# A change to a kernel

A Trainium2 kernel in raw Bass for eight cores. Each change is traced through the code before it is run; then its result is given, and at the end why.

## The inputs

From the reference program:

~~~python
kernel_name = 'mk_sandwich_d1_jaxref_1024_bd904d'
def setup_inputs(seed: int = 0):
    np.random.seed(seed)
    _w = jnp.asarray
    def _L0_attn_setup():
        import jax, jax.numpy as jnp
        import numpy as np
        B, N, E = (2, 2048, 1024)
        H, D = (16, 64)
        BASE = 10000.0
        EPS = 1e-05
        def _lrpe(x, offset=0):
            x = jax.nn.silu(x)
            b, n, h, d = x.shape
            inv_freq = BASE ** (-(jnp.arange(d // 2, dtype=jnp.float32) * 2.0) / d)
            pos = jnp.arange(n, dtype=jnp.float32) + offset
            ang = pos[:, None] * inv_freq[None, :]
            cos = jnp.cos(ang)[None, :, None, :].astype(x.dtype)
            sin = jnp.sin(ang)[None, :, None, :].astype(x.dtype)
            x1, x2 = (x[..., :d // 2], x[..., d // 2:])
            return jnp.concatenate([x1 * cos - x2 * sin, x1 * sin + x2 * cos], axis=-1)
        key = jax.random.key(seed)
        ks = jax.random.split(key, 8)
        std = 0.02
        return {'x': jax.random.normal(ks[0], (B, N, E), dtype=jnp.float32), 'Wq': jax.random.normal(ks[1], (E, E), dtype=jnp.float32) * std, 'Wk': jax.random.normal(ks[2], (E, E), dtype=jnp.float32) * std, 'Wv': jax.random.normal(ks[3], (E, E), dtype=jnp.float32) * std, 'Wo': jax.random.normal(ks[4], (E, E), dtype=jnp.float32) * std, 'Wg1': jax.random.normal(ks[5], (E, D), dtype=jnp.float32) * std, 'Wg2': jax.random.normal(ks[6], (D, E), dtype=jnp.float32) * std, 'gamma': jnp.ones((E,), dtype=jnp.float32), 'beta': jnp.zeros((E,), dtype=jnp.float32)}
    _L0_attn_in = _L0_attn_setup()
    def _L0_ffn_setup():
        import jax, jax.numpy as jnp
        import numpy as np
        B, F, D, H, E, K = (4, 2048, 1024, 2048, 8, 2)
        key = jax.random.key(seed)
        ks = jax.random.split(key, 9)
        sc = lambda k, shape, fan_in: jax.random.normal(k, shape, jnp.float32) * fan_in ** (-0.5)
        return {'x': jax.random.normal(ks[0], (B, F, D), jnp.float32), 'rw1': sc(ks[1], (D, D), D), 'rb1': jnp.zeros((D,), jnp.float32), 'rw2': sc(ks[2], (D, E), D), 'rb2': jnp.zeros((E,), jnp.float32), 'ew1': sc(ks[3], (E, D, H), D), 'eb1': jnp.zeros((E, H), jnp.float32), 'ew2': sc(ks[4], (E, H, D), H), 'eb2': jnp.zeros((E, D), jnp.float32)}
    _L0_ffn_in = _L0_ffn_setup()
    _d = {
        "L0_attn_x": _L0_attn_in["x"],
        "L0_attn_Wq": _L0_attn_in["Wq"],
        "L0_attn_Wk": _L0_attn_in["Wk"],
        "L0_attn_Wv": _L0_attn_in["Wv"],
        "L0_attn_Wo": _L0_attn_in["Wo"],
        "L0_attn_Wg1": _L0_attn_in["Wg1"],
        "L0_attn_Wg2": _L0_attn_in["Wg2"],
        "L0_attn_gamma": _L0_attn_in["gamma"],
        "L0_attn_beta": _L0_attn_in["beta"],
        "L0_ffn_rw1": _L0_ffn_in["rw1"],
        "L0_ffn_rb1": _L0_ffn_in["rb1"],
        "L0_ffn_rw2": _L0_ffn_in["rw2"],
        "L0_ffn_rb2": _L0_ffn_in["rb2"],
        "L0_ffn_ew1": _L0_ffn_in["ew1"],
        "L0_ffn_eb1": _L0_ffn_in["eb1"],
        "L0_ffn_ew2": _L0_ffn_in["ew2"],
        "L0_ffn_eb2": _L0_ffn_in["eb2"],
    }
    _x0 = _d["L0_attn_x"]
    _d["L0_attn_x"] = jax.random.normal(jax.random.fold_in(jax.random.key(seed), 1), (8, 4096, 1024), dtype=_x0.dtype)
    del _x0
    return _d
~~~

## The kernel

This version passes the check below. Parts that the changes do not touch are left out, as marked.

~~~python
import numpy as np
import ml_dtypes
from contextlib import ExitStack
import concourse.bass as bass
import concourse.mybir as mybir
from concourse.bass_utils import run_bass_kernel_spmd
F32 = mybir.dt.float32
BF16 = mybir.dt.bfloat16
U32 = mybir.dt.uint32
AF = mybir.ActivationFunctionType
ALU = mybir.AluOpType
AX = mybir.AxisListType
NB, NTOK, E = 8, 4096, 1024
H, D = 16, 64
C = 128
NCH = NTOK // C
KT = E // 128
NEXP, DH = 8, 2048
KT2 = DH // 128
EPS = 1e-5
RBASE = 10000.0
UNIT = 128
TB = 2 * UNIT
NPAIR, NSINGLE = 32, 7
NBLK = NPAIR + NSINGLE
NEVEN = 20
FIRST1 = 25
NCOL = 2 * NEVEN
NPAD = TB
NROW = NEXP * NTOK + NBLK * TB
NIT = NCH + 3
GROUPS = [(4 * g, 4) for g in range(7)] + [(28, 3), (31, 1)]
NG = len(GROUPS)
NX = 7
NT = 3
NL = 8
NY = 12
SKIP = 4096
# ... lines 39 to 51 left out
class Steps:
    def __init__(self, eng, sem):
        self.eng, self.sem, self.n = eng, sem, 0
    def done(self, inst):
        inst.then_inc(self.sem, 1)
        self.n += 1
    def wait(self):
        self.eng.wait_ge(self.sem, self.n)
def transpose_order():
    uses = [("ln", 0)]
    for i in range(NIT):
        for kind, c in (("t", i - 3), ("o", i - 2), ("ln", i + 1), ("q", i), ("k", i)):
            if 0 <= c < NCH and (kind, c) != ("ln", 0):
                uses.append((kind, c))
    return {use: n + 1 for n, use in enumerate(uses)}
def group_of(c):
    return next(g for g, (first, n) in enumerate(GROUPS) if first <= c < first + n)
def r1_tiles(i):
    if i < 6:
        return None, ()
    if i >= NCH:
        return 6 + i - NCH, range(4 if i == NCH else 0, KT)
    m = (i - 6) % 4 * 2
    return (i - 6) // 4, (m, m + 1)
def logits_group(i):
    if i > NCH:
        return 6 + i - NCH - 1
    return (i - 10) // 4 if i >= 10 and (i - 10) % 4 == 0 else None
def ranks_group(i):
    return (i - 11) // 4 if i >= 11 and (i - 11) % 4 == 0 and i < NCH else None
def ranks_late(i):
    return 6 + i - NCH - 1 if i > NCH else None
def count(n, buffers):
    return len(range(n, NCH, buffers))
def halves(b):
    return (1,) if b >= FIRST1 and b % 2 == 1 else (0, 1)
def upto(b):
    return sum(len(halves(n)) for n in range(b))
def nth(b, j):
    return upto(b) + halves(b).index(j) + 1
def pairs_upto(b):
    return sum(len(halves(n)) == 2 for n in range(b))
def user_of(b, j):
    return b - 1 if j in halves(b - 1) else b - 2
def sums_of(b, j):
    return j if len(halves(b)) == 2 else 0
def same_parity(b):
    return sum(len(halves(n)) for n in range(b % 2, b + 1, 2))
TR = transpose_order()
def build():
    nc = bass.Bass("TRN2", target_bir_lowering=False)
    dt = nc.dram_tensor
    x = dt("x", [NTOK, E], F32, kind="ExternalInput")
    Wq = dt("Wq", [E, E], F32, kind="ExternalInput")
    Wk = dt("Wk", [E, E], F32, kind="ExternalInput")
    Wv = dt("Wv", [E, E], F32, kind="ExternalInput")
    Wo = dt("Wo", [E, E], F32, kind="ExternalInput")
    Wg1 = dt("Wg1", [E, D], F32, kind="ExternalInput")
    Wg2 = dt("Wg2", [D, E], F32, kind="ExternalInput")
    gamma_fm = dt("gamma_fm", [128, KT], F32, kind="ExternalInput")
    beta_fm = dt("beta_fm", [128, KT], F32, kind="ExternalInput")
    rw1 = dt("rw1", [E, E], F32, kind="ExternalInput")
    rb1_fm = dt("rb1_fm", [128, KT], F32, kind="ExternalInput")
    rw2 = dt("rw2", [E, NEXP], F32, kind="ExternalInput")
    rb2_b = dt("rb2_b", [128, NEXP], F32, kind="ExternalInput")
    ew1 = dt("ew1", [NEXP * 128, KT * DH], F32, kind="ExternalInput")
    eb1_rows = dt("eb1_rows", [NEXP * 128, KT2], F32, kind="ExternalInput")
    ew2 = dt("ew2", [NEXP * 128, KT2 * E], F32, kind="ExternalInput")
    eb2 = dt("eb2", [NEXP, E], F32, kind="ExternalInput")
    cosr = dt("cosr", [C, NCH * 32], F32, kind="ExternalInput")
    sinr = dt("sinr", [C, NCH * 32], F32, kind="ExternalInput")
    triu_in = dt("triu", [C, C], F32, kind="ExternalInput")
    ltri_in = dt("ltri", [C, C], F32, kind="ExternalInput")
    ident_in = dt("ident", [C, C], F32, kind="ExternalInput")
    out = dt("out", [NTOK, E], F32, kind="ExternalOutput")
    x1s = dt("x1s", [NTOK, E], F32, kind="Internal")
    ts_ = dt("ts", [NTOK + NPAD, E], BF16, kind="Internal")
    ys = dt("ys", [NTOK + NPAD, E], F32, kind="Internal")
    slots = dt("slots", [NROW, 3], F32, kind="Internal")
    w1s = dt("w1s", [NEXP * 128, KT * DH], BF16, kind="Internal")
    w2s = dt("w2s", [NEXP * 128, KT2 * E], BF16, kind="Internal")
    with ExitStack() as ctx:
        def sb(name, shape, d):
            return ctx.enter_context(nc.sbuf_tensor(name, shape, d))
        def ps(name, shape, d):
            return ctx.enter_context(nc.psum_tensor(name, shape, d))
        def sem(name):
            return ctx.enter_context(nc.semaphore(name))
        half = KT * DH
        wA = sb("wA", [128, 2 * half], BF16)
        wB = sb("wB", [128, 2 * half], BF16)
        w1b = [wA[:, 0:half], wB[:, 0:half]]
        w2b = [wA[:, half:2 * half], wB[:, half:2 * half]]
        def square(w, n):
            return w[:, n * KT * E:(n + 1) * KT * E].rearrange("p (k n) -> p k n", k=KT)
# ... lines 147 to 153 left out
        scr = sb("scr", [128, 33 * 1024 + 512], BF16)
        def carver():
            taken = [0]
            def take(n, d=BF16):
                o, m = taken[0], n * (2 if d == F32 else 1)
                taken[0] = o + m
                v = scr[:, o:o + m]
                return v.bitcast(F32) if d == F32 else v
            return take
# ... lines 163 to 184 left out
        used = [0]
        def temp(n, d=F32):
            o = used[0]
            m = n if d == F32 else n // 2
            used[0] = o + m
            return room[:, o:o + m] if d == F32 else room[:, o:o + m].bitcast(d)
        cmp = temp(NEXP * 32, BF16).rearrange("p (x i) -> p x i", x=NEXP)
        nn = temp(2 * NEXP).rearrange("p (a x) -> p a x", a=2)
        Sn = temp(NEXP)
        cum = temp(2 * NEXP).rearrange("p (a x) -> p a x", a=2)
        wgt = temp(2 * NEXP).rearrange("p (a x) -> p a x", a=2)
        m1, qq = temp(1), temp(1)
        G = temp(2 * NCOL * 8, BF16).rearrange("p (a c x) -> p a c x", a=2, x=8)
        Gn = temp(2 * NCOL * 8, BF16).rearrange("p (a c x) -> p a c x", a=2, x=8)
        es = temp(2 * NCOL).rearrange("p (a c) -> p a c", a=2)
        ss = temp(2 * NCOL).rearrange("p (a c) -> p a c", a=2)
        isS, bey, ee, vv, tt, same, wf = [temp(NCOL) for _ in range(7)]
        fS = temp(8)
        take = carver()
        xg = [take(2 * E).rearrange("p (a n) -> p a n", a=2) for _ in range(2)]
        xT = [take(KT * TB).rearrange("p (k t) -> p k t", k=KT) for _ in range(2)]
        hT = take(KT2 * TB).rearrange("p (k t) -> p k t", k=KT2)
        yo = take(2 * E, F32).rearrange("p (a n) -> p a n", a=2)
        eb2b = [take(E, F32) for _ in range(2)]
        x1x = take(5 * E, F32).rearrange("p (a n) -> p a n", a=5)
        take = carver()
# ... lines 211 to 213 left out
        def x1_of(c):
            if c < 24:
                return x1h[c // 8][:, c % 8, :], c // 8
            return (x1x[:, c - 24, :], 3) if c < 29 else (x1l[:, c - 29, :], 4)
# ... lines 218 to 254 left out
        rR = sb("rR", [128, NCOL], F32)
        oS = sb("oS", [128, 8], F32)
        pcol = sb("pcol", [128, 1], F32)
        ones8 = sb("ones8", [128, NEXP], F32)
        lidx = sb("lidx", [128, NCOL], U32)
        lidx1 = sb("lidx1", [128, 8], U32)
        eidx = sb("eidx", [128, NCOL], U32)
        bidx = sb("bidx", [128, NCOL], U32)
        widx = sb("widx", [128, NCOL], U32)
        lst = [sb(f"lst{i}", [128, 2, 3], F32) for i in range(NL)]
        eb1b = [sb(f"eb1b{i}", [128, KT2], F32) for i in range(4)]
        init = og[:, 0:768].rearrange("p (i c) -> p i c", c=3)
        zero = sb("zero", [128, E // 2], F32)
        zpad = rt
        pa = ps("pa", [128, 1024], F32)
        pb = ps("pb", [128, 1024], F32)
        pc = ps("pc", [128, 1024], F32)
        pT = ps("pT", [128, KT, C], BF16)
        pS = ps("pS", [128, 512], F32)
# ... lines 274 to 280 left out
        id_in, rw_in = sem("id_in"), sem("rw_in")
        misc_in = sem("misc_in")
        tab_in = sem("tab_in")
        x_in = [sem(f"x_in{n}") for n in range(NX)]
        x1_out = [sem(f"x1_out{n}") for n in range(NX)]
        t_out = [sem(f"t_out{n}") for n in range(NT)]
        y_zero = sem("y_zero")
        cast0_out = [sem("cast0_out0"), sem("cast0_out1")]
        cast_out = sem("cast_out")
        list_out, pad_out = sem("list_out"), sem("pad_out")
        slot_out = sem("slot_out")
        g_init, v_init = sem("g_init"), sem("v_init")
        v_step, g_step = sem("v_step"), sem("g_step")
        mv_done = [sem(f"mv_done{n}") for n in range(4)]
        rs_done = [sem(f"rs_done{n}") for n in range(4)]
        ln1_done, oln_done, t_done = sem("ln1_done"), sem("oln_done"), sem("t_done")
        tr_mm, tr_ev = sem("tr_mm"), sem("tr_ev")
        q_mm, k_mm, v_mm, g1_mm, g2_mm = [sem(n) for n in ("q_mm", "k_mm", "v_mm", "g1_mm", "g2_mm")]
        q_silu, k_silu, v_ev, g1_ev, th_done = [sem(n) for n in (
# ... lines 300 to 317 left out
        w1_in = [sem("w1_in0"), sem("w1_in1")]
        w2_in = [sem("w2_in0"), sem("w2_in1")]
        w1_pre, w2_pre = sem("w1_pre"), sem("w2_pre")
# ... lines 321 to 329 left out
        def prog_sync(e):
# ... lines 331 to 349 left out
            e.dma_start(ts_[NTOK:NTOK + NPAD, :].rearrange("(p a) n -> p (a n)", a=2), zb
                        ).then_inc(pad_out, 16)
            for a in range(2):
                e.dma_start(ys[NTOK + a * 128:NTOK + (a + 1) * 128, :], zpad).then_inc(pad_out, 16)
            e.wait_ge(v_init, 3)
            e.wait_ge(wv_in, 16)
            for c in range(4, NX):
                e.dma_start(xb[c], x[c * C:(c + 1) * C, :]).then_inc(x_in[c], 16)
            for i in range(NIT):
                c = i - 3
                if c >= 0:
                    e.wait_ge(t_done, c + 1)
                    e.dma_start(ts_[c * C:(c + 1) * C, :], tb[c % NT]).then_inc(t_out[c % NT], 16)
                c = i - 2
                if 0 <= c < NCH:
# ... lines 365 to 375 left out
                if i == NCH:
                    e.wait_ge(cast0_out[0], 16)
                    e.wait_ge(k_mm, NCH)
                    e.dma_start(w1b[0], w1s[0:128, :]).then_inc(w1_pre, 16)
                if i == NIT - 1:
                    e.wait_ge(cast0_out[1], 16)
                    e.wait_ge(v_mm, NCH)
                    e.wait_ge(ao_mm, NCH)
                    e.dma_start(w2b[0], w2s[0:128, :]).then_inc(w2_pre, 16)
            for n in range(NX):
                e.wait_ge(x1_out[n], 16 * count(n, NX))
            x1v = x1s[:, :].rearrange("(c p) n -> p c n", p=C)
            e.wait_ge(h_mm, KT2 * (NBLK - 1))
            e.dma_start(x1x, x1v[:, 24:29, :]).then_inc(x1_in[3], 16)
            e.dma_start(x1h[0], x1v[:, 0:8, :]).then_inc(x1_in[0], 16)
            e.wait_ge(o_mm, upto(NBLK - 1))
            e.dma_start(x1h[1], x1v[:, 8:16, :]).then_inc(x1_in[1], 16)
            e.wait_ge(h_mm, KT2 * NBLK)
            e.dma_start(x1h[2], x1v[:, 16:24, :]).then_inc(x1_in[2], 16)
            e.wait_ge(y_add[0], 16 * NBLK)
# ... lines 396 to 403 left out
        def prog_gpsimd(e):
            def load(dst, src, signal):
                e.dma_start(dst, src[:, :].rearrange("(k p) n -> p k n", p=128)
                            ).then_inc(signal, 16)
            e.dma_start(identbf[:, :], ident_in[:, :]).then_inc(id_in, 16)
            load(Wq_bf, Wq, wq_in)
# ... lines 410 to 418 left out
            def rstd(kind, n, eps, nmr):
                e.wait_ge(mv_done[kind], n)
                step.done(e.tensor_scalar(ve[:, kind, 1:2], mv[:, kind, 1:2], eps, None, ALU.add))
                step.done(e.tensor_scalar(ve[:, kind, 0:1], mv[:, kind, 0:1], -1.0, None, ALU.mult))
                step.wait()
                step.done(e.tensor_tensor(rs[:, kind, 0:1], ve[:, kind, 1:2], mhalf[:, :], ALU.pow))
                step.wait()
                e.tensor_tensor(nmr, ve[:, kind, 0:1], rs[:, kind, 0:1], ALU.mult
                                ).then_inc(rs_done[kind], 1)
            step.done(e.memset(mhalf[:, :], -0.5))
            step.wait()
            rstd(X, 1, EPS, rs[:, X, 1:2])
            iu = init.bitcast(U32)
# ... lines 432 to 458 left out
            def scatter(c):
                g = group_of(c)
                if c == 0:
                    e.wait_ge(list_out, 32)
                    e.wait_ge(g_init, 17)
                if c == GROUPS[g][0]:
                    e.wait_ge(ridx_done, g + 1)
                    e.wait_ge(pay_done, g + 1)
                for k in range(2):
                    e.indirect_dma_start(
                        slots[:, :], bass.IndirectOffsetOnAxis(ridx[:, c, k:k + 1], 0),
                        pay[:, c, k, :], None).then_inc(slot_out, 16)
            for i in range(NIT):
                if i + 1 < NCH:
                    e.wait_ge(ln1_done, i + 1)
                    rstd(X, i + 2, EPS, rs[:, X, 1:2])
                if i % 2 == 0 and i < 4 * NEXP:
                    n = i // 4
                    rows = slice(n * 128, (n + 1) * 128)
                    signal = cast_out if n else cast0_out[i // 2 % 2]
                    if i % 4 == 0:
                        e.dma_start(w1s[rows, :], ew1[rows, :], max_dma_last_dim=8192
                                    ).then_inc(signal, 16)
                    else:
                        e.dma_start(w2s[rows, :], ew2[rows, :], max_dma_last_dim=8192
                                    ).then_inc(signal, 16)
                if 12 <= i < NCH:
                    scatter(i - 12)
                elif i in (NCH, NCH + 1):
                    for n in range(2):
                        scatter(20 + 2 * (i - NCH) + n)
                elif i == NIT - 1:
                    for c in range(24, 28):
                        scatter(c)
                c = i
# ... lines 494 to 520 left out
            for q in range(NCH // 2):
# ... lines 522 to 526 left out
                step.done(e.tensor_scalar(ve[:, k, 0], mv[:, k, 0], -1.0, None, ALU.mult))
                step.wait()
                step.done(e.tensor_tensor(rs[:, k, 0], ve[:, k, 1],
                                          mhalf[:, :].to_broadcast([128, 2]), ALU.pow))
                step.wait()
                step.done(e.tensor_tensor(ve[:, k, 0], ve[:, k, 0], rs[:, k, 0], ALU.mult))
                step.wait()
                e.tensor_tensor(rs[:, k, 1], ve[:, k, 0], nm3[:, 2 * q:2 * q + 2], ALU.add
                                ).then_inc(frs_done, 1)
        def blocks_gpsimd(e):
            last_row, last_token = e.to_reg(NEXP * 128 - 1), e.to_reg(NTOK + NPAD - 1)
            last_expert = e.to_reg(NEXP - 1)
            def list_in(b):
                if len(halves(b)) == 2:
                    e.indirect_dma_start(
                        lst[b % NL][:, :, :].rearrange("p a c -> p (a c)"), None,
                        slots[:, :].rearrange("(r a) c -> r (a c)", a=2),
                        bass.IndirectOffsetOnAxis(lidx[:, b:b + 1], 0)).then_inc(lst_in[b % NL], 16)
                else:
                    n = (b - FIRST1) // 2
                    e.indirect_dma_start(
                        lst[b % NL][:, 1, :], None, slots[:, :],
                        bass.IndirectOffsetOnAxis(lidx1[:, n:n + 1], 0)).then_inc(lst_in[b % NL], 16)
            def tokens_in(b):
                e.wait_ge(lst_in[b % NL], 16 * (b // NL + 1))
                ids = lst[b % NL][:, :, :].bitcast(U32)
                for j in halves(b):
                    e.indirect_dma_start(
                        xg[b % 2][:, j, :], None, ts_[:, :],
                        bass.IndirectOffsetOnAxis(ids[:, j, 0:1], 0)).then_inc(xg_in[b % 2], 16)
            def bias1_in(b):
                e.indirect_dma_start(
                    eb1b[b % 4][:, :], None, eb1_rows[:, :],
                    bass.IndirectOffsetOnAxis(eidx[:, b:b + 1], 0)).then_inc(eb1_in[b % 4], 16)
            def bias2_in(b):
                e.indirect_dma_start(
                    eb2b[b % 2], None, eb2[:, :],
                    bass.IndirectOffsetOnAxis(bidx[:, b:b + 1], 0),
                    bounds_check=last_expert, oob_is_err=False).then_inc(eb2_in[b % 2], 16)
            def weights_in(b, dst, table, signal):
                e.indirect_dma_start(
                    dst[b % 2], None, table[:, :],
                    bass.IndirectOffsetOnAxis(widx[:, b:b + 1], 0),
                    bounds_check=last_row, oob_is_err=False).then_inc(signal[b % 2], 16)
            e.wait_ge(table_done, 1)
            e.wait_ge(slot_out, 16 * 2 * NCH)
            for b in range(4):
                list_in(b)
            for b in range(2):
                bias1_in(b)
            e.wait_ge(pad_out, 48)
            for n in range(NT):
                e.wait_ge(t_out[n], 16 * count(n, NT))
            tokens_in(0)
            e.wait_ge(cast_out, 16 * 2 * (NEXP - 1))
            e.wait_ge(r1_mm, NG * KT)
            weights_in(1, w1b, w1s, w1_in)
            e.wait_ge(w1_pre, 16)
            weights_in(0, w1b, w1s, w1_in)
            tokens_in(1)
            e.wait_ge(w2_pre, 16)
            weights_in(0, w2b, w2s, w2_in)
            for n in range(NX):
                e.wait_ge(x1_out[n], 16 * count(n, NX))
            e.wait_ge(l_mm, NG)
            weights_in(1, w2b, w2s, w2_in)
            for b in range(2):
                bias2_in(b)
            e.wait_ge(y_zero, 16 * NCH)
            for b in range(NBLK):
                if b + 4 < NBLK:
                    list_in(b + 4)
                if b + 2 < NBLK:
                    if b >= 2:
                        e.wait_ge(h_ev, KT2 * (b - 1))
                    bias1_in(b + 2)
                    e.wait_ge(xt_mm, upto(b + 1))
                    e.wait_ge(base_done, upto(b + 1))
                    tokens_in(b + 2)
                    e.wait_ge(h_mm, KT2 * (b + 1))
                    weights_in(b + 2, w1b, w1s, w1_in)
                if b > 0:
                    e.wait_ge(y_add[0], 16 * b)
                    e.wait_ge(y_add[1], 16 * pairs_upto(b))
                ids = lst[b % NL][:, :, :].bitcast(U32)
                for j in halves(b):
                    n = sums_of(b, j)
                    e.wait_ge(o_ev, nth(b, j))
                    e.indirect_dma_start(
                        ys[:, :], bass.IndirectOffsetOnAxis(ids[:, j, 0:1], 0), yo[:, n, :], None,
                        bounds_check=last_token, compute_op=ALU.add).then_inc(y_add[n], 16)
                if b + 2 < NBLK:
                    weights_in(b + 2, w2b, w2s, w2_in)
                    bias2_in(b + 2)
        def prog_tensor(e):
            def transposes(src, kind, c):
                n = TR[(kind, c)]
                e.wait_ge(tr_ev, n - 1)
                for j in range(KT):
                    t = e.transpose(pT[:, j, :], src[:, j * 128:(j + 1) * 128], identbf[:, :])
                t.then_inc(tr_mm, 1)
            def project(dst, lhs, w, signal):
                for nh in range(2):
                    for k in range(KT):
                        m = e.matmul(dst[:, nh * 512:(nh + 1) * 512], lhs[:, k, :],
                                     w[:, k, nh * 512:(nh + 1) * 512],
                                     start=(k == 0), stop=(k == KT - 1))
                m.then_inc(signal, 1)
            def energies(c, a):
                for j in range(4):
                    tile = 4 * a + j
                    for par in range(2):
                        rows = slice(64 * par, 64 * par + 64)
                        col = par * 512 + j * 128
                        m = e.matmul(pa[:, col:col + 128], kT[rows, tile, :], qT[rows, tile, :],
                                     start=True, stop=True)
                m.then_inc(en_mm, 1)
# ... lines 644 to 651 left out
            for i in range(NIT):
# ... lines 653 to 664 left out
                if g is not None:
                    e.wait_ge(r1_ev, (g + 1) * KT)
                    e.wait_ge(th_done, min(i, NCH))
                    if i > NCH:
                        e.wait_ge(og_done, NCH)
# ... lines 670 to 711 left out
                if 0 <= c < NCH:
                    if c == 0:
                        e.wait_ge(wo_in, 16)
                    e.wait_ge(tr_ev, TR[("o", c)])
                    e.wait_ge(k_silu, min(i + 1, NCH))
                    e.wait_ge(x1_done, c)
                    for nh in range(2):
# ... lines 719 to 737 left out
                if 0 <= c < NCH:
                    e.wait_ge(mask_done, 4 * (c + 1))
                    e.wait_ge(v_ev, min(i + 1, NCH))
                    e.wait_ge(th_done, min(i, NCH))
                    e.wait_ge(sbf_done, 2 * c)
                    for j in range(KT):
# ... lines 744 to 766 left out
                for m in ms:
# ... lines 768 to 770 left out
                    if m % 2 == 0:
                        e.wait_ge(tr_ev, TR[("t", first + n - 1)])
                        e.wait_ge(mask_done, 4 * min(i, NCH))
                    else:
                        e.wait_ge(g1_ev, min(i + 1, NCH))
                    if tiles >= 2:
                        e.wait_ge(r1_ev, tiles - 1)
# ... lines 778 to 804 left out
        def logits(e, g):
            e.wait_ge(l_ev, g)
            for s in range(GROUPS[g][1]):
                for k in range(KT):
                    mm = e.matmul(pl[:, s * NEXP:(s + 1) * NEXP], r1b[:, k, s * C:(s + 1) * C],
                                  rw2_bf[:, k, :], start=(k == 0), stop=(k == KT - 1))
            mm.then_inc(l_mm, 1)
        def ranks(e, g):
# ... lines 813 to 826 left out
            e.matmul(at, ones128[:, :], carry[:, :].unsqueeze(1).to_broadcast([128, n, NEXP]),
                     start=False, stop=True, skip_group_check=True).then_inc(rank_mm, 1)
        def blocks_tensor(e):
            e.wait_ge(x1_done, NCH)
            e.wait_ge(tr_ev, len(TR))
            e.wait_ge(sbf_done, 2 * NCH)
            for b in range(NBLK):
                if b == 0:
                    tokens_t(e, 0)
                    e.wait_ge(table_done, 1)
                if b == 0:
                    e.wait_ge(w1_pre, 16)
                e.wait_ge(w1_in[b % 2], 16 * (b // 2 + 1))
                e.wait_ge(xt_ev, upto(b + 1))
                if b > 0:
                    e.wait_ge(o_ev, nth(user_of(b, 0), 0))
                cols = slice(halves(b)[0] * C, TB)
                for m in range(KT2):
                    n = b * KT2 + m
                    if n >= 4:
                        e.wait_ge(h_ev, n - 3)
                    for k in range(KT):
                        mm = e.matmul(ph[m % 4][:, cols],
                                      w1b[b % 2][:, k * DH + m * 128:k * DH + (m + 1) * 128],
                                      xT[b % 2][:, k, cols], start=(k == 0), stop=(k == KT - 1))
                    mm.then_inc(h_mm, 1)
                if b + 1 < NBLK:
                    tokens_t(e, b + 1)
                if b == 0:
                    e.wait_ge(w2_pre, 16)
                e.wait_ge(w2_in[b % 2], 16 * (b // 2 + 1))
                e.wait_ge(h_ev, KT2 * (b + 1) - 2)
                for j in halves(b):
                    if b > 0 and j == 1:
                        e.wait_ge(o_ev, upto(b))
                    for nh in range(2):
                        for k in range(KT2):
                            if j == halves(b)[0] and nh == 0 and k == KT2 - 2:
                                e.wait_ge(h_ev, KT2 * (b + 1))
                            mm = e.matmul(po[j][:, nh * 512:(nh + 1) * 512],
                                          hT[:, k, j * C:(j + 1) * C],
# ... lines 868 to 870 left out
        def tokens_t(e, b):
            e.wait_ge(xg_in[b % 2], 16 * same_parity(b))
            for j in halves(b):
                if b > 0:
                    e.wait_ge(xt_ev, nth(user_of(b, j), j))
                for k in range(KT):
                    t = e.transpose(pt[j][:, k, :], xg[b % 2][:, j, k * 128:(k + 1) * 128],
                                    identbf[:, :])
                t.then_inc(xt_mm, 1)
        def prog_scalar(e):
            def norm(dst, src, kind, n, signal):
                e.wait_ge(rs_done[kind], n)
                e.activation(dst, src, AF.Identity, bias=rs[:, kind, 1:2], scale=rs[:, kind, 0:1]
                             ).then_inc(signal, 1)
            def evict_t(dst, kind, c):
                e.wait_ge(tr_mm, TR[(kind, c)])
                e.copy(dst, pT[:, :, :]).then_inc(tr_ev, 1)
            e.wait_ge(x_in[0], 16)
            norm(lnb, xb[0], X, 1, ln1_done)
            evict_t(ln1T, "ln", 0)
            tiles = 0
            for i in range(NIT):
                c = i - 3
                if c >= 0:
                    if c >= NT:
                        e.wait_ge(t_out[c % NT], 16 * (c // NT))
                        e.wait_ge(tr_mm, TR[("t", c - NT)])
                    norm(tb[c % NT], xb[c % NX], X1, c + 1, t_done)
                c = i - 2
# ... lines 900 to 1009 left out
        def routed_s(e, g):
            e.wait_ge(dd_done, g + 1)
            e.wait_ge(pay_done, g)
            n = GROUPS[g][1]
            e.activation(dth[:, 0:n], dd[:, 0:n], AF.Tanh, scale=0.5).then_inc(dth_done, 1)
# ... lines 1015 to 1030 left out
        def prog_vector(e):
            step = Steps(e, v_step)
            def then(inst):
                step.done(inst)
                step.wait()
            def stats(src, kind, signal):
                for nh in range(2):
                    step.done(e.bn_stats(st[:, kind, nh, :], src[:, nh * 512:(nh + 1) * 512]))
                step.wait()
                e.bn_aggr(mv[:, kind, :], st[:, kind, :, :].rearrange("p a b -> p (a b)")
                          ).then_inc(signal, 1)
            def masks(c, a):
                e.wait_ge(en_mm, 2 * c + a + 1)
                for par in range(2):
                    e.tensor_tensor(eT[:, a, par, :, :],
                                    pa[:, par * 512:(par + 1) * 512].rearrange(
                                        "p (j t) -> p j t", j=4),
                                    trium[:, :].unsqueeze(1).to_broadcast([128, 4, C]), ALU.mult
                                    ).then_inc(mask_done, 1)
            def logits_ev(g):
                n = GROUPS[g][1]
                e.wait_ge(l_mm, g + 1)
                e.tensor_tensor(lsb[:, 0:n, :], pl[:, 0:n * NEXP].rearrange("p (s x) -> p s x", s=n),
                                rb2_sb[:, :].unsqueeze(1).to_broadcast([128, n, NEXP]), ALU.add
                                ).then_inc(l_ev, 1)
            def choices(g):
# ... lines 1057 to 1060 left out
                for s in range(n):
                    step.done(e.max(mx[:, s, :], lsb[:, s, :]))
                step.wait()
                for s in range(n):
                    step.done(e.max_index(ix[:, s, :], mx[:, s, :], lsb[:, s, :]))
                e.wait_ge(dth_done, g)
                e.tensor_tensor(dd[:, 0:n], mx[:, 0:n, 0], mx[:, 0:n, 1], ALU.subtract
                                ).then_inc(dd_done, 1)
                step.wait()
                then(e.tensor_copy(ixf[:, 0:n, :], ix[:, 0:n, 0:2]))
                for k in range(2):
# ... lines 1072 to 1074 left out
                if g > 0:
                    e.wait_ge(rank_mm, g)
                    step.done(e.tensor_tensor(carry[:, :], carry[:, :], Ms[:, :], ALU.add))
                step.wait()
                e.tensor_tensor(Mb[:, 0:n, :], oh[:, 0, 0:n, :], oh[:, 1, 0:n, :], ALU.add
                                ).then_inc(m_done, 1)
# ... lines 1081 to 1083 left out
            def ranks_ev(g):
                n = GROUPS[g][1]
                e.wait_ge(rank_mm, g + 1)
                e.tensor_tensor(tmp[:, 0:n, :], prk[:, 0:n * NEXP].rearrange("p (s x) -> p s x", s=n),
                                base8[:, 0:n, :], ALU.add).then_inc(rank_ev, 1)
            def places(g):
# ... lines 1090 to 1097 left out
                for k in range(2):
                    step.done(e.tensor_tensor(prod[:, k, 0:n, :], oh[:, k, 0:n, :], tmp[:, 0:n, :],
                                              ALU.mult))
                step.wait()
                for k in range(2):
                    step.done(e.reduce_sum(rf[:, 0:n, k], prod[:, k, 0:n, :], axis=AX.X))
                step.wait()
                e.tensor_copy(ridx[:, cs, :], rf[:, 0:n, :]).then_inc(ridx_done, 1)
            def block_table():
# ... lines 1107 to 1127 left out
                for a in range(2):
                    step.done(e.tensor_tensor(
                        G[:, a, :, 0:7], kk[:, a, :].unsqueeze(2).to_broadcast([128, NCOL, 7]),
                        cum[:, a, 0:7].unsqueeze(1).to_broadcast([128, NCOL, 7]), ALU.is_ge))
                step.wait()
                for a in range(2):
                    step.done(e.reduce_sum(es[:, a, :], G[:, a, :, 0:7], axis=AX.X))
                    step.done(e.tensor_tensor(
                        Gn[:, a, :, 0:7], G[:, a, :, 0:7],
                        wgt[:, a, 0:7].unsqueeze(1).to_broadcast([128, NCOL, 7]), ALU.mult))
                step.wait()
                for a in range(2):
                    step.done(e.reduce_sum(ss[:, a, :], Gn[:, a, :, 0:7], axis=AX.X))
                then(e.tensor_tensor(ee, es[:, 1, :], es[:, 0, :], ALU.subtract))
                step.done(e.tensor_tensor(ee, ee, isS, ALU.mult))
                step.done(e.tensor_tensor(vv, kk[:, 0, :], ss[:, 0, :], ALU.subtract))
                then(e.scalar_tensor_tensor(tt, ss[:, 1, :], nn[:, 1, 0:1], kk[:, 0, :], ALU.add,
                                            ALU.subtract))
                step.done(e.tensor_tensor(ee, ee, es[:, 0, :], ALU.add))
                then(e.tensor_tensor(tt, tt, ss[:, 0, :], ALU.add))
                one = lambda t: t.rearrange("p (i a) -> p a i", a=2)[:, 1, FIRST1 // 2:NEVEN]
                step.done(e.tensor_tensor(tt, tt, isS, ALU.mult))
                step.done(e.tensor_tensor(fS, one(bey), oS[:, :], ALU.subtract))
                step.done(e.tensor_scalar(wf, ee, 128.0, pcol[:, :], ALU.mult, ALU.add))
                step.done(e.tensor_scalar(same[:, 0:1], ee[:, 0:1], 0.0, None, ALU.is_equal))
                step.done(e.memset(same[:, 1:2], 0.0))
                then(e.tensor_tensor(same[:, 2:NCOL], ee[:, 2:NCOL], ee[:, 0:NCOL - 2],
                                     ALU.is_equal))
                step.done(e.tensor_tensor(vv, vv, tt, ALU.add))
                step.done(e.tensor_tensor(fS, fS, one(isS), ALU.mult))
                step.done(e.tensor_copy(eidx[:, :], wf))
                step.done(e.scalar_tensor_tensor(widx[:, :], same, float(SKIP), wf,
                                                 ALU.mult, ALU.add))
                step.done(e.tensor_copy(bidx[:, 0:2], ee[:, 0:2]))
                then(e.scalar_tensor_tensor(bidx[:, 2:NCOL], same[:, 2:NCOL], float(SKIP),
                                            ee[:, 2:NCOL], ALU.mult, ALU.add))
                step.done(e.tensor_tensor(fS, fS, oS[:, :], ALU.add))
                then(e.scalar_tensor_tensor(tt, ee, float(NTOK // TB), vv, ALU.mult, ALU.add))
                step.done(e.tensor_scalar(lidx[:, :], tt, float(TB // 2), pcol[:, :],
                                          ALU.mult, ALU.add))
                then(e.scalar_tensor_tensor(fS, one(tt), 2.0, fS, ALU.mult, ALU.add))
                step.done(e.tensor_scalar(lidx1[:, :], fS, float(UNIT), pcol[:, :],
                                          ALU.mult, ALU.add))
                step.wait()
                e.engine_nop().then_inc(table_done, 1)
            def tokens_ev(b):
                if b >= 2:
                    e.wait_ge(h_mm, KT2 * (b - 1))
                for j in halves(b):
                    e.wait_ge(xt_mm, nth(b, j))
                    e.tensor_copy(xT[b % 2][:, :, j * C:(j + 1) * C], pt[j]).then_inc(xt_ev, 1)
            def blocks():
                for b in range(NBLK):
# ... lines 1181 to 1184 left out
                    for j in halves(b):
# ... lines 1186 to 1188 left out
                        if b > 0:
                            e.wait_ge(y_add[sums_of(b, j)], 16 * (pairs_upto(b) if j and
                                                                  sums_of(b, j) else b))
                        then(e.tensor_scalar(sums, eb2b[b % 2], lst[b % NL][:, j, 1:2], None,
# ... lines 1193 to 1209 left out
            for i in range(NIT):
# ... lines 1211 to 1216 left out
                if c < NCH:
                    if c == 0:
                        e.wait_ge(tab_in, 32)
                        e.wait_ge(pad_out, 48)
                    e.wait_ge(q_silu, c + 1)
                    if c > 0:
# ... lines 1223 to 1280 left out
            e.wait_ge(rank_mm, NG)
            step.wait()
            e.tensor_tensor(carry[:, :], carry[:, :], Ms[:, :], ALU.add).then_inc(m_done, 1)
            block_table()
# ... lines 1285 to 1305 left out
_NC_CACHE = None
def _get_nc():
    global _NC_CACHE
    if _NC_CACHE is None:
        _NC_CACHE = build()
    return _NC_CACHE
def kernel(**inputs):
# ... lines 1313 to 1315 left out
    by_partition = lambda a: f32(a.reshape(NEXP, -1, 128, a.shape[2]).transpose(0, 2, 1, 3)
                                 .reshape(NEXP * 128, -1))
    base = {
        "Wq": g["L0_attn_Wq"], "Wk": g["L0_attn_Wk"], "Wv": g["L0_attn_Wv"],
        "Wo": g["L0_attn_Wo"], "Wg1": g["L0_attn_Wg1"], "Wg2": g["L0_attn_Wg2"],
        "gamma_fm": f32(g["L0_attn_gamma"].reshape(KT, 128).T),
        "beta_fm": f32(g["L0_attn_beta"].reshape(KT, 128).T),
        "rw1": g["L0_ffn_rw1"],
        "rb1_fm": f32(g["L0_ffn_rb1"].reshape(KT, 128).T),
        "rw2": g["L0_ffn_rw2"],
        "rb2_b": f32(np.broadcast_to(g["L0_ffn_rb2"], (128, NEXP))),
        "ew1": by_partition(g["L0_ffn_ew1"]),
        "eb1_rows": f32(g["L0_ffn_eb1"].reshape(NEXP, KT2, 128).transpose(0, 2, 1)
                        .reshape(NEXP * 128, KT2)),
        "ew2": by_partition(g["L0_ffn_ew2"]),
        "eb2": g["L0_ffn_eb2"],
        "cosr": cos_rep, "sinr": sin_rep, "triu": triu, "ident": ident,
        "ltri": np.triu(np.ones((C, C), dtype=np.float32), 1),
    }
    xfull = g["L0_attn_x"]
    in_maps = []
    for b in range(NB):
        m = dict(base)
        m["x"] = np.ascontiguousarray(xfull[b])
# ... lines 1340 to 1346 left out
~~~

## The check

Each version is built for the chip and then run in the instruction-level simulator with its race detector on. The run must end, and the outputs must be finite and agree with the reference within bounds. A version can fail by a data race, a semaphore race, a deadlock, NaN or inf, wrong values, a read of memory that it has not written, or a refusal by the build. The simulator fills memory that was never written with NaN and refuses most reads of bytes that still belong to an earlier tile. The race detector takes semaphore waits and drains, with what follows from them, as order. Queue order serves between TensorE's matmuls and transposes, except in the row-tile case below; on another engine it does not order a compute instruction's write after an earlier compute instruction's read, whatever the distance. It also counts as data races, when nothing orders them, two engines on one PSUM bank and 32-partition quadrant, reads included; two matmuls from different row tiles of one tiling mode into one bank and quadrant; and two Pool instructions in which different Q7 cores both read or both write the same 16 partitions, the cores being counted from each operand's start partition. A wait on an engine's compute instruction covers its earlier compute instructions. Most reads of SBUF or PSUM bytes last written under another tensor's name are refused, padding included.

## Change 1, to the kernel above

~~~diff
--- before.py
+++ after.py
@@ -26,6 +26,9 @@
 NEVEN = 20
 FIRST1 = 25
 NCOL = 2 * NEVEN
+NCAST = 6
+NF32 = 16
+PIECE = 16
 NPAD = TB
 NROW = NEXP * NTOK + NBLK * TB
 NIT = NCH + 3
@@ -95,6 +98,8 @@
     return b - 1 if j in halves(b - 1) else b - 2
 def sums_of(b, j):
     return j if len(halves(b)) == 2 else 0
+def fetches(b):
+    return sum(3 if n < NF32 else 1 for n in range(b % 2, b + 1, 2))
 def same_parity(b):
     return sum(len(halves(n)) for n in range(b % 2, b + 1, 2))
 TR = transpose_order()
@@ -114,9 +119,9 @@
     rb1_fm = dt("rb1_fm", [128, KT], F32, kind="ExternalInput")
     rw2 = dt("rw2", [E, NEXP], F32, kind="ExternalInput")
     rb2_b = dt("rb2_b", [128, NEXP], F32, kind="ExternalInput")
-    ew1 = dt("ew1", [NEXP * 128, KT * DH], F32, kind="ExternalInput")
+    ew1 = dt("ew1", [NEXP * 128 * 2, KT * DH // 2], F32, kind="ExternalInput")
     eb1_rows = dt("eb1_rows", [NEXP * 128, KT2], F32, kind="ExternalInput")
-    ew2 = dt("ew2", [NEXP * 128, KT2 * E], F32, kind="ExternalInput")
+    ew2 = dt("ew2", [NEXP * 128 * 2, KT2 * E // 2], F32, kind="ExternalInput")
     eb2 = dt("eb2", [NEXP, E], F32, kind="ExternalInput")
     cosr = dt("cosr", [C, NCH * 32], F32, kind="ExternalInput")
     sinr = dt("sinr", [C, NCH * 32], F32, kind="ExternalInput")
@@ -198,7 +203,7 @@
         Gn = temp(2 * NCOL * 8, BF16).rearrange("p (a c x) -> p a c x", a=2, x=8)
         es = temp(2 * NCOL).rearrange("p (a c) -> p a c", a=2)
         ss = temp(2 * NCOL).rearrange("p (a c) -> p a c", a=2)
-        isS, bey, ee, vv, tt, same, wf = [temp(NCOL) for _ in range(7)]
+        isS, bey, ee, vv, tt, same, wf, raw, skip, wk = [temp(NCOL) for _ in range(10)]
         fS = temp(8)
         take = carver()
         xg = [take(2 * E).rearrange("p (a n) -> p a n", a=2) for _ in range(2)]
@@ -261,6 +266,7 @@
         eidx = sb("eidx", [128, NCOL], U32)
         bidx = sb("bidx", [128, NCOL], U32)
         widx = sb("widx", [128, NCOL], U32)
+        widx32 = sb("widx32", [128, 2, NF32], U32)
         lst = [sb(f"lst{i}", [128, 2, 3], F32) for i in range(NL)]
         eb1b = [sb(f"eb1b{i}", [128, KT2], F32) for i in range(4)]
         init = og[:, 0:768].rearrange("p (i c) -> p i c", c=3)
@@ -287,6 +293,7 @@
         y_zero = sem("y_zero")
         cast0_out = [sem("cast0_out0"), sem("cast0_out1")]
         cast_out = sem("cast_out")
+        late_out = sem("late_out")
         list_out, pad_out = sem("list_out"), sem("pad_out")
         slot_out = sem("slot_out")
         g_init, v_init = sem("g_init"), sem("v_init")
@@ -472,16 +479,13 @@
                 if i + 1 < NCH:
                     e.wait_ge(ln1_done, i + 1)
                     rstd(X, i + 2, EPS, rs[:, X, 1:2])
-                if i % 2 == 0 and i < 4 * NEXP:
-                    n = i // 4
-                    rows = slice(n * 128, (n + 1) * 128)
-                    signal = cast_out if n else cast0_out[i // 2 % 2]
-                    if i % 4 == 0:
-                        e.dma_start(w1s[rows, :], ew1[rows, :], max_dma_last_dim=8192
-                                    ).then_inc(signal, 16)
-                    else:
-                        e.dma_start(w2s[rows, :], ew2[rows, :], max_dma_last_dim=8192
-                                    ).then_inc(signal, 16)
+                for n in range(2 * NCAST):
+                    if n * NCH // (2 * NCAST) == i:
+                        rows = slice(n // 2 * 128, (n // 2 + 1) * 128)
+                        dst, src = ((w1s, ew1), (w2s, ew2))[n % 2]
+                        e.dma_start(dst[rows, :], src[:, :].rearrange("(r q) n -> r (q n)", q=2)[rows, :],
+                                    max_dma_last_dim=8192
+                                    ).then_inc(cast_out if n >= 2 else cast0_out[n], 16)
                 if 12 <= i < NCH:
                     scatter(i - 12)
                 elif i in (NCH, NCH + 1):
@@ -563,35 +567,52 @@
                     eb2b[b % 2], None, eb2[:, :],
                     bass.IndirectOffsetOnAxis(bidx[:, b:b + 1], 0),
                     bounds_check=last_expert, oob_is_err=False).then_inc(eb2_in[b % 2], 16)
+            late = 2 * (NEXP - NCAST) * 128 // PIECE
+            last_half, last_cast = e.to_reg(NEXP * 128 * 2 - 1), e.to_reg(NCAST * 128 - 1)
             def weights_in(b, dst, table, signal):
                 e.indirect_dma_start(
-                    dst[b % 2], None, table[:, :],
+                    dst[b % 2], None, table[0:NCAST * 128, :] if b < NF32 else table[:, :],
                     bass.IndirectOffsetOnAxis(widx[:, b:b + 1], 0),
-                    bounds_check=last_row, oob_is_err=False).then_inc(signal[b % 2], 16)
+                    bounds_check=last_cast if b < NF32 else last_row, oob_is_err=False).then_inc(signal[b % 2], 16)
+            def other_in(b, dst, source, signal):
+                if b >= NF32:
+                    return
+                e.wait_ge(signal[b % 2], 16 * (fetches(b) - 2))
+                for q in range(2):
+                    e.indirect_dma_start(
+                        dst[b % 2][:, q * half // 2:(q + 1) * half // 2], None, source[:, :],
+                        bass.IndirectOffsetOnAxis(widx32[:, q, b:b + 1], 0),
+                        bounds_check=last_half, oob_is_err=False).then_inc(signal[b % 2], 16)
             e.wait_ge(table_done, 1)
             e.wait_ge(slot_out, 16 * 2 * NCH)
-            for b in range(4):
+            for b in range(2):
                 list_in(b)
+            for n in range(NT):
+                e.wait_ge(t_out[n], 16 * count(n, NT))
+            e.wait_ge(pad_out, 48)
+            tokens_in(0)
             for b in range(2):
                 bias1_in(b)
-            e.wait_ge(pad_out, 48)
-            for n in range(NT):
-                e.wait_ge(t_out[n], 16 * count(n, NT))
-            tokens_in(0)
-            e.wait_ge(cast_out, 16 * 2 * (NEXP - 1))
+            for b in range(2, 4):
+                list_in(b)
+            e.wait_ge(cast_out, 16 * (2 * NCAST - 2))
+            e.wait_ge(w1_pre, 16)
+            weights_in(0, w1b, w1s, w1_in)
+            e.wait_ge(w2_pre, 16)
+            weights_in(0, w2b, w2s, w2_in)
+            other_in(0, w1b, ew1, w1_in)
+            other_in(0, w2b, ew2, w2_in)
             e.wait_ge(r1_mm, NG * KT)
             weights_in(1, w1b, w1s, w1_in)
-            e.wait_ge(w1_pre, 16)
-            weights_in(0, w1b, w1s, w1_in)
             tokens_in(1)
-            e.wait_ge(w2_pre, 16)
-            weights_in(0, w2b, w2s, w2_in)
             for n in range(NX):
                 e.wait_ge(x1_out[n], 16 * count(n, NX))
             e.wait_ge(l_mm, NG)
             weights_in(1, w2b, w2s, w2_in)
             for b in range(2):
                 bias2_in(b)
+            other_in(1, w1b, ew1, w1_in)
+            other_in(1, w2b, ew2, w2_in)
             e.wait_ge(y_zero, 16 * NCH)
             for b in range(NBLK):
                 if b + 4 < NBLK:
@@ -603,8 +624,11 @@
                     e.wait_ge(xt_mm, upto(b + 1))
                     e.wait_ge(base_done, upto(b + 1))
                     tokens_in(b + 2)
+                    if b + 2 == NF32:
+                        e.wait_ge(late_out, 16 * late)
                     e.wait_ge(h_mm, KT2 * (b + 1))
                     weights_in(b + 2, w1b, w1s, w1_in)
+                    other_in(b + 2, w1b, ew1, w1_in)
                 if b > 0:
                     e.wait_ge(y_add[0], 16 * b)
                     e.wait_ge(y_add[1], 16 * pairs_upto(b))
@@ -618,6 +642,13 @@
                 if b + 2 < NBLK:
                     weights_in(b + 2, w2b, w2s, w2_in)
                     bias2_in(b + 2)
+                    other_in(b + 2, w2b, ew2, w2_in)
+                for n in range(3 * b, min(3 * b + 3, late)):
+                    m, r = n * PIECE // 128, (NCAST * 128 + n // 16 * 128 + n % 8 * PIECE)
+                    rows = slice(r, r + PIECE)
+                    dst, src = ((w1s, ew1), (w2s, ew2))[m % 2]
+                    e.dma_start(dst[rows, :], src[:, :].rearrange("(r q) n -> r (q n)", q=2)[rows, :],
+                                max_dma_last_dim=8192).then_inc(late_out, 16)
         def prog_tensor(e):
             def transposes(src, kind, c):
                 n = TR[(kind, c)]
@@ -836,7 +867,7 @@
                     e.wait_ge(table_done, 1)
                 if b == 0:
                     e.wait_ge(w1_pre, 16)
-                e.wait_ge(w1_in[b % 2], 16 * (b // 2 + 1))
+                e.wait_ge(w1_in[b % 2], 16 * fetches(b))
                 e.wait_ge(xt_ev, upto(b + 1))
                 if b > 0:
                     e.wait_ge(o_ev, nth(user_of(b, 0), 0))
@@ -854,7 +885,7 @@
                     tokens_t(e, b + 1)
                 if b == 0:
                     e.wait_ge(w2_pre, 16)
-                e.wait_ge(w2_in[b % 2], 16 * (b // 2 + 1))
+                e.wait_ge(w2_in[b % 2], 16 * fetches(b))
                 e.wait_ge(h_ev, KT2 * (b + 1) - 2)
                 for j in halves(b):
                     if b > 0 and j == 1:
@@ -1148,6 +1179,7 @@
                 one = lambda t: t.rearrange("p (i a) -> p a i", a=2)[:, 1, FIRST1 // 2:NEVEN]
                 step.done(e.tensor_tensor(tt, tt, isS, ALU.mult))
                 step.done(e.tensor_tensor(fS, one(bey), oS[:, :], ALU.subtract))
+                step.done(e.tensor_scalar(raw, ee, NCAST - 0.5, None, ALU.is_ge))
                 step.done(e.tensor_scalar(wf, ee, 128.0, pcol[:, :], ALU.mult, ALU.add))
                 step.done(e.tensor_scalar(same[:, 0:1], ee[:, 0:1], 0.0, None, ALU.is_equal))
                 step.done(e.memset(same[:, 1:2], 0.0))
@@ -1156,8 +1188,19 @@
                 step.done(e.tensor_tensor(vv, vv, tt, ALU.add))
                 step.done(e.tensor_tensor(fS, fS, one(isS), ALU.mult))
                 step.done(e.tensor_copy(eidx[:, :], wf))
-                step.done(e.scalar_tensor_tensor(widx[:, :], same, float(SKIP), wf,
-                                                 ALU.mult, ALU.add))
+                step.done(e.tensor_copy(skip[:, 0:NCOL], same))
+                step.wait()
+                step.done(e.tensor_tensor(skip[:, 0:NF32], same[:, 0:NF32], raw[:, 0:NF32], ALU.max))
+                step.wait()
+                then(e.scalar_tensor_tensor(widx[:, :], skip, float(SKIP), wf,
+                                            ALU.mult, ALU.add))
+                then(e.tensor_tensor(skip[:, 0:NF32], same[:, 0:NF32], skip[:, 0:NF32],
+                                     ALU.subtract))
+                then(e.scalar_tensor_tensor(wk[:, 0:NF32], skip[:, 0:NF32], float(SKIP),
+                                            wf[:, 0:NF32], ALU.mult, ALU.add))
+                for q in range(2):
+                    step.done(e.tensor_scalar(widx32[:, q, :], wk[:, 0:NF32], 2.0,
+                                              2.0 * SKIP + q, ALU.mult, ALU.add))
                 step.done(e.tensor_copy(bidx[:, 0:2], ee[:, 0:2]))
                 then(e.scalar_tensor_tensor(bidx[:, 2:NCOL], same[:, 2:NCOL], float(SKIP),
                                             ee[:, 2:NCOL], ALU.mult, ALU.add))
@@ -1324,10 +1367,10 @@
         "rb1_fm": f32(g["L0_ffn_rb1"].reshape(KT, 128).T),
         "rw2": g["L0_ffn_rw2"],
         "rb2_b": f32(np.broadcast_to(g["L0_ffn_rb2"], (128, NEXP))),
-        "ew1": by_partition(g["L0_ffn_ew1"]),
+        "ew1": by_partition(g["L0_ffn_ew1"]).reshape(NEXP * 128 * 2, -1),
         "eb1_rows": f32(g["L0_ffn_eb1"].reshape(NEXP, KT2, 128).transpose(0, 2, 1)
                         .reshape(NEXP * 128, KT2)),
-        "ew2": by_partition(g["L0_ffn_ew2"]),
+        "ew2": by_partition(g["L0_ffn_ew2"]).reshape(NEXP * 128 * 2, -1),
         "eb2": g["L0_ffn_eb2"],
         "cosr": cos_rep, "sinr": sin_rep, "triu": triu, "ident": ident,
         "ltri": np.triu(np.ones((C, C), dtype=np.float32), 1),
~~~

### Trace

**Step 1. The diff in order.**
- Constants: NCAST=6, NF32=16, PIECE=16. New function `fetches(b)`.
- `ew1`, `ew2` are declared as [2048, 8192] F32, and the host reshapes them to match.
- Three new temps, `raw`, `skip`, `wk`, come from `room`. New SBUF tensor `widx32` [128,2,16] U32. New semaphore `late_out`.
- The up-front casts cover 6 experts and are spread over the i loop.
- `weights_in` gets a shorter table and bound for b<16. New `other_in` gathers F32 half rows with a cast.
- The opening of `blocks_gpsimd` is reordered. The block loop gains `other_in`, a `late_out` wait, and late cast pieces.
- `blocks_tensor` waits on `16 * fetches(b)`.
- `block_table` computes `raw`, `skip`, `wk`, `widx32`.

**Step 2. Up-front casts.** `n * NCH // (2 * NCAST) == i` with 32 and 12 gives i = 0, 2, 5, 8, 10, 13, 16, 18, 21, 24, 26, 29. All lie below NIT=35, so each of the twelve is issued once. n=0 raises `cast0_out[0]`, n=1 raises `cast0_out[1]`, and ten raise `cast_out` to 160. The new wait is `16 * (2 * NCAST - 2)` = 160, so it is reachable and complete. Sync's waits on `cast0_out` keep one increment of 16 each. The source view `"(r q) n -> r (q n)"` merges stride 8192 with a run of 8192, so it is a contiguous [1024,16384], and row r is the old row r. A casting DMA must be issued from GpSimd, as the Trainium skill says on DMA, and these are.

**Step 3. Late pieces.** `late` = 2·2·128/16 = 32. Block 0 issues n=0..2, block 5 issues 15..17, block 10 issues 30 and 31.
- n=0: m=0, w1, r=768.
- n=8: m=1, w2, r=768.
- n=16: m=2, w1, r=768+128=896.
- n=31: m=3, w2, r=896+112=1008, ending at 1024.

Every row of experts 6 and 7 is written once in each table. `e.wait_ge(late_out, 16 * late)` stands at b=14, where b+2=16. All 32 were issued by b=10 on the same program, so the value 512 comes, and the full total admits no partial landing.

**Step 4. Do late writes race with gathers for b<16?** Those gathers read `table[0:NCAST * 128, :]`, rows 0..767, with bound 767. The late pieces write rows 768 and up. The first gather over the whole table is for b=16, after the wait; its w2 twin follows in the same iteration. Sync reads only rows 0..127. The regions are disjoint or ordered.

**Step 5. The index arithmetic.** For columns below 16, `skip` = max(same, raw), with raw = (ee ≥ 5.5).
- Expert 3, not same: skip 0, widx = wf ≤ 511+, in bounds. Then same−skip = 0, wk = wf, widx32 = 2wf+8192+q > 2047, skipped.
- Expert 6, not same: widx = wf+4096 > 767, skipped. same−skip = −1, wk = wf−4096, widx32 = 2wf−8192+8192+q = 2wf+q, at most 2047. It is the q half of the row.
- Same: skip is 1, both are out of bounds, and the buffer keeps the weights of block b−2.

For column 0 with expert 0, `same` is 1 and the weights come from the preload; with expert 7 it is raw and gets loaded. Column 1 has `same` 0, so something always fills buffer 1. Columns 16 up take `skip` = same. At b=16 a match with b=14 finds the buffer correctly filled by either path. Negative values exist only in F32 `wk`; the U32 outputs are nonnegative. All numbers are far below 2^24.

**Step 6. Vector order.** The Trainium skill says the pipeline flush does not make a same-engine read-after-write safe, so each pair needs its wait. `raw` reads `ee` after the `then` on `tt`, whose wait covers the `ee` add. `then(... same[:, 2:NCOL] ...)` covers `raw`, `wf`, `same`. The `skip` copy is followed by `step.wait()` before max overwrites columns 0..15. A second wait precedes `widx`. The in-place subtraction comes after a `then`, so the read by `widx` is over. `wk` and then `widx32` each follow a `then`. The two `widx32` writes are covered by later waits before `engine_nop().then_inc(table_done, 1)`, on which Pool waits. Every new pair is closed.

**Step 7. Semaphore counts.** fetches(0)=3, fetches(2)=6, fetches(14)=24, fetches(16)=25, fetches(38)=24+12=36. Block 0: `weights_in` brings `w1_in[0]` to 16; `other_in` waits 16·(3−2)=16, issues two, total 48, and TensorE waits 48. Block 2: 64, wait 16·4=64, then 96. At block 16 only one DMA is issued: 400 = 16·25. Could the wait of 64 be met by other increments? `weights_in(2)` follows `e.wait_ge(h_mm, KT2 * (b + 1))`, and those matmuls followed the wait for 48, so only one DMA is outstanding. For w2, `weights_in(b+2)` follows `o_ev` for both halves of b, hence the w2 wait. Odd blocks run likewise. Exact.

**Step 8. Overlap on the weight buffers.** `weights_in` and `other_in` name the same destination, but `other_in` waits for the former's full count. Its two DMAs write columns 0..8191 and 8192..16383 of 16384. The next writer comes after `h_mm` or `o_ev`. No unordered pair.

**Step 9. The reordered opening.** Block 0's fetches now precede the `r1_mm` wait. w1b[0] is already written by sync's preload after `k_mm`, and w2b[0] after `v_mm` and `ao_mm`; Pool waits `w1_pre` and `w2_pre` first. These also carry `cast0_out`, so expert 0's rows are cast before any gather. w1b[1] still follows `r1_mm`, and w2b[1] still follows `l_mm` and `x1_out`. `tokens_in(0)` keeps `pad_out`, `t_out`, its list wait and `slot_out`. `tokens_in(1)` still follows `r1_mm`. No wait was lost.

**Step 10. Deadlock.** Pool's new waits are on its own DMAs already issued, or on preloads that need attention matmuls only. A skipped gather must still signal, which blocks b≥2 with `same` already rely on through the unchanged bounds-check option. Pool's stall in `other_in` comes before the `y_add` writes, but TensorE's block b does not need those fetches. No cycle appears.

**Step 11. Legality and space.** An F32 half row is 32 KiB, landing as 16 KiB of BF16; the gather is issued from GpSimd, where the skill's table allows casts. `widx32[:, q, b:b+1]` is [128,1]. `widx32` adds 128 bytes per partition. The temps grow from 1274 to 1394 F32 words; the size of `room` is in left-out lines, so this cannot be summed. Other uses of `w1_in` in left-out lines also stay unseen.

**Step 12. Weighing.** No fault was found. The riskiest new access is the F32 gather over a buffer that the cast gather also names, closed by `e.wait_ge(signal[b % 2], 16 * (fetches(b) - 2))`. The remaining doubt is the hidden size of `room` and the builder's acceptance of a casting gather. The forecast is a pass.

Verdict before the run: it passes the check (chance of passing: 80 in 100).

### Result

The version passed the check. It also gave the right result on a Trainium2 chip.

## Why change 1 passed

A near version failed with a data race:

~~~text
RaceCondition: Single-core race (core 0)
WRITE(scr) without proper synchronization with prior op READ(scr) which is DVE instruction #988, but this WRITE is only synchronized with DVE instructions through #987.
Prior Instruction I-4921 : DVE TensorScalarPtr out=[dt.uint32@widx_set:[[40, 128], [1, 40]]] in=[dt.float32@scr_set+14106:[[17152, 128], [1, 40]], 4096, dt.float32@scr_set+14026:[[17152, 128], [1, 40]]] op0=AluOpType.mult reverse0=False op1=AluOpType.add reverse1=False apply_transpose=False is_tensor_scalar_addr=False is_scalar_tensor_tensor=True is_tensor_tensor_scan=False negate_second_output=False  update:S[v_step]++1
[cut]
~~~

From that version to this one (the hunks that bear on the fault; 4 others are left out):

~~~diff
--- before.py
+++ after.py
@@ -1184,6 +1193,6 @@
                 step.done(e.tensor_tensor(skip[:, 0:NF32], same[:, 0:NF32], raw[:, 0:NF32], ALU.max))
                 step.wait()
-                step.done(e.scalar_tensor_tensor(widx[:, :], skip, float(SKIP), wf,
-                                                 ALU.mult, ALU.add))
+                then(e.scalar_tensor_tensor(widx[:, :], skip, float(SKIP), wf,
+                                            ALU.mult, ALU.add))
                 then(e.tensor_tensor(skip[:, 0:NF32], same[:, 0:NF32], skip[:, 0:NF32],
                                      ALU.subtract))
~~~

The passing version reuses `skip` in place. `widx` is computed from all 40 columns of `skip`, and the next Vector instruction overwrites columns 0 to 15 with `same - skip`. In this version `then(e.scalar_tensor_tensor(widx[:, :], skip, ...` puts a `v_step` wait between that read and the overwrite.

The near version had `step.done(` there, with the last `step.wait()` before it. Its message fits. DVE #988 writes `widx_set`, multiplies `scr_set+14106` by 4096 and adds `scr_set+14026`. Two 40-word temps, `raw` after `wf`, separate those offsets, so 14106 is `skip` and 14026 is `wf`. The later WRITE was synchronized only through #987, and #987 is likely the `max`. The cut message does not print the writer, but it is likely the in-place subtraction.

The rule comes from the check: on an engine other than TensorE, queue order does not order a compute instruction's write after an earlier compute instruction's read.

The second exposure is the two gathers into one weight buffer. Here `e.wait_ge(signal[b % 2], 16 * (fetches(b) - 2))` orders them. The printed hunk does not show how the near version issued them, and its message reports the Vector pair, so nothing here tests those gathers without the wait.

The trace in hindsight. The forecast was right. Step 6 decided it: "The in-place subtraction comes after a `then`, so the read by `widx` is over" is exactly the line the near version lacked.

Step 10 is false in two phrases. "preloads that need attention matmuls only": sync also waits `cast0_out[0]` and `cast0_out[1]` at 16 each, and `t_done` in its loop. "Pool's stall in `other_in` comes before the `y_add` writes" holds for w1 only; the w2 call follows block b's scatters. No cycle results. Step 5 is false in one phrase too, "Negative values exist only in F32 `wk`": the F32 `skip` also holds -1 after the in-place subtraction for a raw expert that is not `same`. The U32 outputs stay nonnegative.

Step 12 ranked the paired gathers riskiest, while the run showed the Vector read. Recounted sums in steps 3, 5, 7 and 11 hold. Steps 11 and 12 left the `room` size and the casting gather open; the pass settles both for the build.

To carry over. When a change reuses a Vector temporary in place, find the wait between the last instruction that reads it and the overwrite, because this check does not count queue order there. When two gathers can write the same bytes of one buffer, look for a full-count wait between them.
